# A change to a kernel

A Trainium2 kernel in raw Bass. Each change is traced through the code before it is run; then its result is given, and at the end why.

## The inputs

From the reference program:

~~~python
kernel_name = 'mk_conv_preact_d4_conv_nchw32_r2_b2d618'
~~~

The reference program's inputs, by name, type and shape:

~~~text
x: float32 [4, 32, 256, 256]
L0_conv_weight: float32 [32, 32, 3, 3]
L0_conv_bias: float32 [32]
L1_conv_weights1: float32 [32, 32, 32, 32]
L1_conv_weights2: float32 [32, 32, 32, 32]
L2_conv_conv_w: float32 [32, 32]
L2_conv_conv_b: float32 [32]
L3_conv_conv_w: float32 [1152, 201]
L3_conv_bn_gamma: float32 [1152]
L3_conv_bn_beta: float32 [1152]
L3_conv_bn_mean: float32 [1152]
L3_conv_bn_var: float32 [1152]
~~~

## The kernel

This version passes the check below. Parts that the changes do not touch are left out, as marked.

~~~python
import itertools
from contextlib import ExitStack
import concourse.bass as bass
from concourse import mybir
ALU = mybir.AluOpType
ACT = mybir.ActivationFunctionType
AX = mybir.AxisListType
F32 = mybir.dt.float32
BF16 = mybir.dt.bfloat16
F32R = mybir.dt.float32r
ds = bass.ds
B, C, H, W = 4, 32, 256, 256
P = 128
HO, WO = H // 2, W // 2
PW = WO + 2
IMG_N = (HO + 2) * PW
MODES = 32
RT = 4
NT = HO // RT
TILE = RT * WO
NPOOL = 5
KW = 52
TAPS3 = 9
FEAT = C * 3
EPS = 1e-5
NCH, CR = 8, 16
CN = CR * WO
L1PE = NT + 8 + 4
NPAIR = NT // 2
RP = 2 * RT
NBLK = HO // RP
UN = RT * PW
OUTS = [16 * (NT // 4 - (k > 1)) for k in range(4)]
ARENA = 27968
LINKS = 46
ADDS = 8 + 7
NADDS = ADDS * NPAIR
NTWO = 3 * NPAIR
MIX_AT = (0, 1, 2, 3, 1, 0, 2, 4, 3, 5, 0, 1, 2, 4, 5, 3)
MIX_DONE = (1, 0, 2, 3, 5, 4, 6, 7, 9, 8, 10, 11, 13, 12, 15, 14)
MIX_DVE = (1, 5, 9, 13, 15)
MIX_POOL = (0, 2, 3, 4, 6, 7, 8, 10, 11, 12, 14)
L1ACT, L1DVE = NT // 2 + 7, NT // 2 + 1
GROUP_AT = (1, 2, 3, 5, 6, 8, 9, 11)
ACROSS_AT = (4, 7, 10, 12)
ACROSS_BANK = (0, 1, 7, 0)
FR = RT + 1
FN = FR * PW
NSH = 6
MXR = 3 * 3 * 3 * WO
MXI = MXR // 3
NW5 = 15
FIRST = (18, 19, 23)
NORM_ACT, NORM_POOL = (0, 1, 2, 3, 5), (4, 6, 7)
NGN = len(NORM_ACT) + 1
WAVES = ((0, 8), (8, 8), (16, 8), (24, 4))
HALF = 13
EARLY = 32
AHEAD = 2
MAXV = 127.0
MAGIC = 12582912.0
MAX_ROWS = [(i, jj) for i in range(3) for jj in range(3)]
CST = {}
# ... lines 64 to 68 left out
CST_N = _n
def shifts(radius, m, n):
    found = [(d, 2 * d + m - n + radius) for d in (-1, 0, 1)]
    found = [(d, k) for d, k in found if 0 <= k <= 2 * radius]
    return found[0][0], found[0][1], len(found)
def pool_adds(k, n):
    return n if k == 0 else 8 + n - (n >= 3)
def pool_windows(parity):
    return [(i * H // NPOOL - parity + 1) // 2 for i in range(NPOOL)]
def build(nc, x, w0, b0, w2, w2t, b2, mixw, w3a, w3b, bn, cst, out):
    with ExitStack() as ctx:
        def sb(name, n, dt=F32):
            return ctx.enter_context(nc.sbuf_tensor(name, [P, n], dt))
        def sem(name):
            return ctx.enter_context(nc.semaphore(name))
# ... lines 84 to 95 left out
        psum = ctx.enter_context(nc.psum_tensor("psum", [P, 8, 512], F32))
        SMALL_BANK = 6
        bn_dram = nc.dram_tensor("bn_dram", (2, 9 * P), F32, kind="Internal").ap()
        mx_dram = nc.dram_tensor("mx_dram", (HO + 1, MXR), F32, kind="Internal").ap()
        grid = img[:, :].rearrange("p (r w) -> p r w", w=PW)
        def rows(r, n, c=1, w=WO):
            return grid[:, ds(r, n), c:c + w]
        def tile4(ap):
            return ap.rearrange("p (r w) -> p r w", w=WO)
        def cs(name, p0=0, p1=P):
            return consts[p0:p1, CST[name][0]:CST[name][1]]
        def wk(off, n, p0=0, p1=P):
            return work[p0:p1, off:off + n]
        used = [0]
        def col(n=1):
            used[0] += n
            assert used[0] <= 288
            return small[:, used[0] - n:used[0]]
# ... lines 114 to 128 left out
        def wkr(off, n):
            return workr[:, off:off + n]
# ... lines 131 to 141 left out
        CONV_BANKS = (6, 7, 0, 1)
# ... lines 143 to 166 left out
        TERMS = ((3, (4, 5)), (1, (6, 7)), (0, (0, 2)), (2, (1, 3)))
        pairs = img[:, :].rearrange("p (t two w) -> p t two w", two=2, w=PW)
        def tap_parts(taps, radius, quads):
            ts = taps.rearrange("p (dy dx n o) -> p dy dx n o", dy=3, dx=3, n=4)
            for m2, m1, n2, n1 in itertools.product(range(2), repeat=4):
                if 2 * m2 + m1 in quads:
                    dy, ky, ny = shifts(radius, m1, n1)
                    dx, kx, nx = shifts(radius, m2, n2)
                    yield (ts[:, dy + 1:dy + 1 + ny, dx + 1:dx + 1 + nx, 2 * n2 + n1, :], slice(64 * m2 + 32 * m1, 64 * m2 + 32 * m1 + 32),
                           slice(ky, ky + 2 * ny - 1, 2), slice(kx, kx + 2 * nx - 1, 2))
# ... lines 177 to 180 left out
        def urow(t, i):
            return t[:, UN * i:UN * i + UN].rearrange("p (r w) -> p r w", w=PW)
        r_t = [wk(4 * 9 * PW * k, 4 * 9 * PW) for k in range(2)]
        a_t = [wk(9360 + 9 * PW * k, 9 * PW) for k in range(2)]
        b_t = [wk(11700 + 10 * PW * k, 10 * PW) for k in range(2)]
# ... lines 186 to 188 left out
        xp = [wkr(17924 + 2 * TILE * p, 2 * TILE) for p in range(2)]
# ... lines 190 to 194 left out
        mzq = mz.rearrange("p (m1 jj v w) -> p v m1 jj w", m1=2, jj=3, v=3)
# ... lines 196 to 204 left out
        s_mx0, s_tail, s_guard = sem("s_mx0"), sem("s_tail"), sem("s_guard")
# ... lines 206 to 212 left out
        s_w = [sem(f"s_mixw{k}") for k in range(6)]
        s_prodv, s_prod, s_mix, s_dup, s_ost, s_gz = sem("s_prodv"), sem("s_prod"), sem("s_mix"), sem("s_dup"), sem("s_ost"), sem("s_gz")
        s_inv, s_inva, s_invd, s_y1, s_x2 = sem("s_inv"), sem("s_inva"), sem("s_invd"), sem("s_y1"), sem("s_x2")
        s_pg, s_filt, s_fdiag, s_fsp, s_fbc, s_taps = (sem("s_pg"), sem("s_filt"), sem("s_fdiag"), sem("s_fsp"),
                                                       sem("s_fbc"), sem("s_taps"))
        s_conv2, s_x3, s_edge = sem("s_conv2"), sem("s_x3"), sem("s_edge")
        s_gn3, s_gn3p = sem("s_gn3"), sem("s_gn3p")
        s_mxp, s_mxr, s_mxz, s_mxd, s_mxe = sem("s_mxp"), sem("s_mxr"), sem("s_mxz"), sem("s_mxd"), sem("s_mxe")
        s_u, s_uh, s_ul, s_third, s_mid, s_sum2, s_sum1, s_clear, s_ones = (
            sem("s_u"), sem("s_uh"), sem("s_ul"), sem("s_third"), sem("s_mid"), sem("s_sum2"), sem("s_sum1"), sem("s_clear"), sem("s_ones"))
        s_ab3 = [sem(f"s_planes{k}") for k in range(2)]
        s_b0, s_gh, s_gl, s_shh, s_shl = (sem("s_shifted"), sem("s_gh"), sem("s_gl"), sem("s_shh"), sem("s_shl"))
# ... lines 225 to 231 left out
        s_held, s_res, s_ident = sem("s_held"), sem("s_res"), sem("s_ident")
        def hold(eng, s, value):
            eng.wait_ge(s, value)
            eng.sem_inc(s_held, 1)
        V, A, G, T = nc.vector, nc.scalar, nc.gpsimd, nc.tensor
        sbk = psum[:, SMALL_BANK, :]
        class Chain:
            def __init__(self, eng, s, base):
                self.eng, self.s, self.base, self.n = eng, s, base, 0
            def __call__(self, ins):
                self.n += 1
                ins.then_inc(self.s, 1)
                self.eng.wait_ge(self.s, self.base + self.n)
        def load_maxima(eng, t8, p):
            eng.dma_start(xp[p][64:91, :].bitcast(F32).rearrange("p (r w) -> p r w", w=WO),
                          mx_dram.rearrange("r (n w) -> n r w", w=WO)[:, ds(t8, RP), :]).then_inc(s_odd[p], 16)
        def swapped(d, h):
            return psum[:, (0, 1, 7, 6)[2 * h + d], 256 * h:256 * h + 256]
        def normalised(b, e):
            if e in NORM_POOL:
                return s_gn3p, b * len(NORM_POOL) + NORM_POOL.index(e) + 1
            return s_gn3, b * NGN + NORM_ACT.index(e) + 2
        def weights_in(b, c):
            k = MIX_AT[c]
            return s_w[k], 16 * (b * MIX_AT.count(k) + MIX_AT[:c + 1].count(k))
        def product(c):
            w4o = wr[MIX_AT[c]].rearrange("p (o m) -> p o m", o=4)
            return w4o, w4o, spec[:, 256 * (c // 4):256 * (c // 4) + 256].unsqueeze(1).to_broadcast([P, 4, 256])
        block = ctx.enter_context(nc.Block())
        @block.sync
        def _(sp):
# ... lines 263 to 277 left out
            for b in range(B):
                def load_chunk(b, e):
                    sp.wait_ge(s_res, b * NT + (4 * e + 4))
                    sp.dma_start(rows(1 + CR * e, CR),
                                 x[b, :, CN * e:CN * (e + 1)].rearrange("p (r w) -> p r w", w=WO)
                                 ).then_inc(s_x[e], 16)
                for e in range(3 if b else 0, NCH):
                    load_chunk(b, e)
                for k in range(4):
                    hold(sp, s_out[k], b * OUTS[k] + 1)
                hold(sp, s_tail, b * 32 + 16)
                sp.wait_ge(s_w5, 16 * NW5)
                def load_weights(c):
                    k = MIX_AT[c]
                    sp.dma_start(wr[k], mixw[:, 1024 * c:1024 * c + 1024]).then_inc(s_w[k], 16)
                def load_again(c):
                    before = max(d for d in range(c) if MIX_AT[d] == MIX_AT[c])
                    sp.wait_ge(s_mix, b * 16 + (MIX_DONE.index(before) + 1))
                    load_weights(c)
# ... lines 297 to 305 left out
                def load_planes(u8, k):
                    n9 = ds(u8 * PW, 9 * PW)
                    sp.dma_start(a_t[k][0:32, :], img[0:32, n9]).then_inc(s_ab3[k], 16)
                    sp.dma_start(b_t[k][0:32, PW:10 * PW], img[32:64, n9]).then_inc(s_ab3[k], 16)
                    sp.dma_start(a_t[k][64:128, :], img[0:64, n9]).then_inc(s_ab3[k], 16)
                    sp.dma_start(a_t[k][32:64, :], img[64:96, n9]).then_inc(s_ab3[k], 16)
                    sp.dma_start(b_t[k][32:64, PW:10 * PW], img[96:128, n9]).then_inc(s_ab3[k], 16)
                    sp.dma_start(b_t[k][64:128, PW:10 * PW], img[64:128, n9]).then_inc(s_ab3[k], 16)
                def load_pixels(u8, k):
                    for q in range(4):
                        for n in range(4):
                            sp.dma_start(r_t[k][32 * n:32 * n + 32, 9 * PW * q:9 * PW * (q + 1)],
                                         img[32 * q:32 * q + 32, ds(u8 * PW, 9 * PW)]).then_inc(s_inr[k], 16)
                def store(n):
                    hold(sp, s_acc, b * NADDS + (n // 2 * ADDS + pool_adds(n % 2, 8) + 8))
                    sp.dma_start(out[b, :, TILE * n:TILE * n + TILE], acc_t[n % 4]).then_inc(s_out[n % 4], 16)
                def load_next(i):
                    p = i % 2
                    if i < NPAIR - 2:
                        if i % 2 == 0:
                            hold(sp, *normalised(b, i // 2 + 1))
                        hold(sp, s_fmax, b * NT + (2 * i + 2))
                        load_planes(RP * (i + 2), p)
                    if i:
                        store(2 * i - 2)
                        store(2 * i - 1)
                    hold(sp, s_pd, b * (9 * NT) + (18 * i + 18))
                    if i == 0:
                        hold(sp, s_mxd, b * 64 + 64)
                    load_maxima(sp, RP * (i + 1), (p + 1) % 2)
                    load_pixels(RP * (i + 1), (p + 1) % 2)
                hold(sp, *normalised(b, 0))
                load_planes(0, 0)
                load_pixels(0, 0)
                hold(sp, s_ones, b * 2 + 2)
                hold(sp, s_mxd, b * 64 + 32)
                load_maxima(sp, 0, 0)
                load_planes(RP, 1)
                for i in range(NPAIR - 1):
                    load_next(i)
                    if b + 1 < B and i in (10, 12, 14):
                        load_chunk(b + 1, i // 2 - 5)
                store(NT - 4)
                store(NT - 3)
                for p in range(2):
                    hold(sp, s_ab3[p], b * (96 * (NPAIR // 2)) + 96 * (NPAIR // 2))
                    hold(sp, s_inr[p], b * (256 * (NPAIR // 2)) + 256 * (NPAIR // 2))
            for k in range(4):
                sp.wait_ge(s_out[k], B * OUTS[k] + 1)
            sp.wait_ge(s_tail, 16 + B * 32)
        @block.tensor
        def _(pe):
            def bank(n):
                return psum[:, n, :]
            def image_row(r):
                return img[:, r * PW + 1:r * PW + 1 + WO]
            pe.wait_ge(s_const, 16 * 8)
            pe.wait_ge(s_mom0, 1)
# ... lines 364 to 368 left out
            def group_stats(b, g):
                pe.wait_ge(s_gnin, b * 3 + (g + 1))
                T.matmul(sbk[:, 0:2], cs("group"), mv, start=True, stop=True).then_inc(s_gnps, 1)
            def keep_clock(n, k):
                for _ in range(n):
                    T.matmul(bank(k), taps0[:, 0:P], taps0[:, 0:512], start=True, stop=True)
            for b in range(B):
                with pe.Fori(0, NCH) as e:
                    for v in range(4):
                        if v == 0:
                            pe.wait_ge(s_q, b * (NCH + 1) + e + 1)
                        if v == 3:
                            pe.wait_ge(s_q, b * (NCH + 1) + e + 2)
                        if v >= 2 and b:
                            pe.wait_ge(s_pd, b * (9 * NT) + 11 + v)
                        pe.wait_ge(s_x1, b * NT + e * 4 + (v + 1))
# ... lines 385 to 391 left out
                for g in range(NT):
# ... lines 393 to 396 left out
                    mm.then_inc(s_l1pe, 1)
                keep_clock(4, 0)
                dw = cs("dftw").rearrange("p (m f) -> p m f", m=2)
                hc = cs("dfth").rearrange("p (m s k) -> p m s k", m=2, s=2)
                av = dft_a.rearrange("p (m c s l) -> p m c s l", m=2, c=C, s=2)
                def across_rows(q):
                    pe.wait_ge(s_l1act, b * L1ACT + (NT // 2 + 1 + 2 * q))
                    if q == 0:
                        pe.wait_ge(s_l1dve, b * L1DVE + (NT // 2 + 1))
                    if q == 3:
                        pe.wait_ge(s_spec, b * 4 + 1)
                    for m1 in range(2):
                        for s in range(2):
                            mm = T.matmul(bank(ACROSS_BANK[q])[:, 0:256], hc[:, m1, s, :], av[:, m1, 8 * q:8 * q + 8, s, :],
                                          start=(m1 + s == 0), stop=(m1 + s == 2))
                    mm.then_inc(s_l1pe, 1)
# ... lines 413 to 437 left out
                def across_halves(q, h):
                    for d in range(2):
                        mm = T.matmul(swapped(d, h), cs("twice")[:, P * d:P * d + P],
                                      mixed[q][:, 256 * h:256 * h + 256], start=(q == 0), stop=(q == 3))
                    return mm
                keep_clock(4, 2)
                pe.wait_ge(s_spec, b * 4 + 4)
                for q in range(3):
                    pe.wait_ge(s_mix, b * 16 + (4 * q + 4))
                    for h in range(2):
                        across_halves(q, h)
                keep_clock(6, 2)
                for h in range(2):
                    pe.wait_ge(s_mix, b * 16 + (2 * h + 14))
                    across_halves(3, h).then_inc(s_dup, 1)
                for g in range(16):
                    if g % 4 == 0:
# ... lines 455 to 462 left out
                    mm.then_inc(s_inv, 1)
                keep_clock(6, 0)
                pe.wait_ge(s_inva, b * 16 + 16)
                pe.wait_ge(s_invd, b * 16 + 16)
                for g in range(NT):
                    if g >= 4:
                        pe.wait_ge(s_x2, b * NT + (g - 3))
                    for r in range(RT):
                        mm = T.matmul(bank(2 + g % 4)[:, P * r:P * r + P], gsp[:, RT * g + r, :], cs("idftw"),
                                      start=True, stop=True)
                    mm.then_inc(s_y1, 1)
                keep_clock(32, 0)
                group_stats(b, 1)
                keep_clock(18, 0)
                pe.wait_ge(s_pg, b + 1)
                T.matmul(sbk[:, 0:25], w2r[:, :], pg, start=True, stop=True)
                T.matmul(sbk[:, 32:33], w2r[:, :], pb, start=True, stop=True).then_inc(s_filt, 1)
                keep_clock(5, 0)
                pe.wait_ge(s_fdiag, b + 1)
                for at, n in ((0, 512), (512, 288)):
                    mm = T.matmul(bank(4 + at // 512)[:, 0:n], w2c[0:C, :], fdiag[0:C, at:at + n], start=True, stop=True)
                mm.then_inc(s_fsp, 1)
                keep_clock(20, 0)
                with pe.Fori(0, NBLK // 2) as j:
                    for p in range(2):
                        for i, (slot, banks) in enumerate(TERMS):
                            if p == 0:
                                pe.wait_ge(s_taps, b * 4 + (i + 1))
                            if i % 2 == 0:
                                pe.wait_ge(s_ul, b * (2 * NBLK) + j * 4 + (2 * p + i // 2 + 5))
                            if i == 0:
                                pe.wait_ge(s_mid, b * (2 * NBLK) + j * 4 + (2 * p + 2))
                            if i == 2:
                                pe.wait_ge(s_x3, b * (2 * NBLK) + j * 4 + (2 * p + 2))
                            for dx in range(3):
                                for n, (wt, part) in enumerate(((taps2h, uh[p]), (taps2h, ul[p]), (taps2l, uh[p]))):
                                    at = P * (3 * slot + dx)
                                    mm = T.matmul(bank(banks[p]), wt[:, at:at + P], urow(part, i)[:, :, dx:dx + WO],
                                                  start=(dx + n == 0), stop=(dx + n == 4))
                            mm.then_inc(s_conv2, 1)
                pe.wait_ge(s_mid, b * (2 * NBLK) + 2 * NBLK + 2)
                keep_clock(12, 4)
                group_stats(b, 2)
                keep_clock(14, 4)
                for g in range(NT):
                    if g == 0:
# ... lines 509 to 519 left out
                    mm.then_inc(s_mxp, 1)
                keep_clock(5, 0)
                pe.wait_ge(s_mxr, b * NT + NT)
                for q in range(4):
                    mm = T.transpose(bank(5)[:, P * q:P * q + P], mxt[:, P * q:P * q + P], cs("ident"))
                mm.then_inc(s_mxp, 1)
                def features(j, v):
                    p, k = divmod(v, 2)
                    hi, lo = (t[k].rearrange("p (r w) -> p r w", w=PW)[:, 1:FR, 1:WO + 1] for t in (gh, gl))
                    pe.wait_ge(s_gl, b * NT + j * 4 + (v + 1))
                    pe.wait_ge(s_shh, b * (4 * NT) + j * 16 + (4 * v + 4))
                    pe.wait_ge(s_shl, b * (2 * NT) + j * 8 + (2 * v + 2))
                    return ((0, hi, P), (0, lo, P), (1, hi, P), (2, ys[k], P), (3, xs[p][k], 93))
                def product(m, n, terms, parts):
                    for i in parts:
                        wt, ft, kr = terms[i]
                        mm = T.matmul(bank(m % 6), w5[wt][0:kr, P * n:P * n + P], ft[0:kr], start=(i == 0), stop=(i == 4))
                    return mm
                def tile(j, v, first=False):
                    terms = features(j, v)
                    if v % 2 == 0:
                        pe.wait_ge(s_odd[v // 2], b * (16 * NT // 4) + j * 16 + 16)
                    for n in range(9):
                        m = 9 * v + n
                        if first and m == 5:
                            pe.wait_ge(s_mxz, b * 8 + 8)
                            pe.wait_ge(s_mxl, b * 4 + 4)
                        pe.wait_ge(s_pd, b * (9 * NT) + j * 36 + (m + 13))
                        product(m, n, terms, range(5)).then_inc(s_y3, 1)
# ... lines 549 to 555 left out
        def _(act):
# ... lines 557 to 575 left out
            def root(b, g):
                act.wait_ge(s_ve, b * 3 + (g + 1))
                A.activation(sd, ve, ACT.Sqrt, scale=-1.0).then_inc(s_sd, 1)
            for b in range(B):
# ... lines 580 to 582 left out
                def to_grid(e):
                    act.wait_ge(s_x[e], b * 16 + 16)
                    if e >= 2:
                        act.wait_ge(s_q, b * (NCH + 1) + (e - 1))
                    A.activation(tile4(ybuf[e % 2]), rows(1 + CR * e, CR), ACT.Identity,
                                 bias=o0[:, b:b + 1], scale=a0[:, b:b + 1]).then_inc(s_y, 1)
                def add_bias(e):
                    chunk = rows(1 + CR * e, CR)
                    A.activation(chunk, chunk, ACT.Identity, bias=b0c, scale=1.0).then_inc(s_xb, 1)
                def squares0(e):
                    act.wait_ge(s_x1, b * NT + (4 * e + 8))
                    if b + e:
                        act.wait_ge(s_sq0, b * NCH + e)
                    A.activation(tile4(sqjunk), rows(1 + CR * e, CR), ACT.Square, accum_out=sq2[:, 8 + e:9 + e]).then_inc(s_sq0, 1)
# ... lines 597 to 625 left out
                def sums1(n, t0, tiles):
                    act.wait_ge(s_x2, b * NT + (t0 + tiles))
                    src = rows(RT * t0 + 1, RT * tiles)
                    dst = unused[:, 0:TILE * tiles].rearrange("p (r w) -> p r w", w=WO)
                    act.wait_ge(s_sum1, b * 9 + (n + 1))
                    A.activation(dst, src, ACT.Square, accum_out=sq2[:, n + 7:n + 8]).then_inc(s_sum1, 1)
                even, odd = pool_windows(0), pool_windows(1)
                def side_columns(g):
                    t0, tiles = WAVES[g]
                    n, step = RT * tiles, odd[3] - odd[1]
                    if g:
                        act.wait_ge(s_unfold, b * 20 + (5 * g - 1))
                    for p0, p1, at, slot in ((0, P, even[1] + 2 * HALF - 2, HALF - 1), (0, 64, odd[1] + KW // 2, HALF), (64, P, odd[1], HALF)):
                        A.copy(odd_folds[p0:p1, :, 0:n, slot],
                               grid[p0:p1, RT * t0 + 1:RT * t0 + 1 + n, 1 + at:2 + at + step:step].rearrange("p r l -> p l r")
                               ).then_inc(s_side, 1)
# ... lines 642 to 648 left out
                def high2(j, p, free=True):
                    for h in range(2):
                        act.wait_ge(s_u, b * (4 * NBLK) + j * 8 + (4 * p + 2 * h + 2))
                        if free:
                            act.wait_ge(s_conv2, b * (4 * NBLK) + j * 8 + (4 * p + 2 * h - 6))
                        half = slice(2 * UN * h, 2 * UN * h + 2 * UN)
                        A.activation(uh[p][:, half], ut[p][:, half], ACT.Identity, scale=(0.5 if h == 0 else 1.0)
                                     ).then_inc(s_uh, 1)
                def copy_third(j, p):
                    blk = 2 * j + p
                    act.wait_ge(s_conv2, b * (4 * NBLK) + (4 * blk + 2))
                    act.wait_ge(s_mid, b * (2 * NBLK) + (2 * blk + 4))
                    A.copy(third, psum[:, 6 + p, :]).then_inc(s_third, 1)
                def squares(blk):
                    act.wait_ge(s_edge, b * NBLK + (blk + 1))
                    act.wait_ge(s_sum2, b * (2 * NBLK) + 2 * blk + 1)
                    A.activation(unused[:, 0:2 * TILE].rearrange("p (r w) -> p r w", w=WO), rows(8 * blk + 1, RP), ACT.Square,
                                 accum_out=sq2[:, blk:blk + 1]).then_inc(s_sum2, 2)
                def sums(j, p):
                    blk = 2 * j + p
                    act.wait_ge(s_edge, b * NBLK + (blk + 1))
                    r8 = rows(8 * blk + 1, RP)
                    act.wait_ge(s_sum2, b * (2 * NBLK) + 2 * blk + 1)
                    A.activation(unused[:, 0:2 * TILE].rearrange("p (r w) -> p r w", w=WO), r8, ACT.Identity,
                                 accum_out=sm2[:, ds(blk, 1)]).then_inc(s_sum2, 1)
                    act.wait_ge(s_sum2, b * (2 * NBLK) + 2 * blk + 2)
                    A.activation(unused[:, 0:2 * TILE].rearrange("p (r w) -> p r w", w=WO), r8, ACT.Square,
                                 accum_out=sq2[:, ds(blk, 1)]).then_inc(s_sum2, 1)
# ... lines 677 to 703 left out
                def normalise(r0, n):
                    A.activation(rows(r0, n), rows(r0, n), ACT.Identity, bias=nmr, scale=rstd).then_inc(s_gn3, 1)
                def record(mq, r1):
                    for v in (0, 2):
                        A.copy(mzq[0:r1, v, :, 1:3, :], mq[0:r1]).then_inc(s_mxz, 1)
                        A.copy(mzq[0:r1, v, :, 0, 1:WO], mq[0:r1, :, 1, 0:WO - 1]).then_inc(s_mxz, 1)
                def write_record(r0, r1, turn):
                    act.wait_ge(s_mxz, b * 8 + 4 * turn)
                    act.wait_ge(s_mxl, b * 4 + 2 * turn)
                    act.wait_ge(s_guard, b * 3 + 3)
                    act.dma_start(mx_dram[r0:r1, MXI:MXR], mz[r0:r1, :].bitcast(F32)).then_inc(s_mxd, 16)
                    act.dma_start(mx_dram[r0 + 1:r1 + 1, 0:MXI], mz[r0:r1, MXI:2 * MXI].bitcast(F32)).then_inc(s_mxd, 16)
                def shifted(j, p, k):
                    act.wait_ge(s_ab3[p], b * (96 * (NPAIR // 2)) + j * 96 + 96)
                    act.wait_ge(s_gl, b * NT + j * 4 + (2 * p + k))
                    at = RT * k * PW
                    A.copy(fps[0:64, :], b_t[p][0:64, at:at + FN]).then_inc(s_b0, 1)
                    A.copy(fps[64:128, :], b_t[p][64:128, PW + at - 1:PW + at - 1 + FN]).then_inc(s_b0, 1)
                def high(j, p, k, free=True):
                    act.wait_ge(s_fmax, b * NT + j * 4 + (2 * p + k + 1))
                    if free:
                        act.wait_ge(s_y3, b * (9 * NT) + j * 36 + (18 * p + 9 * k - 9))
                    A.copy(gh[k], fps).then_inc(s_gh, 1)
                def sides(t):
                    g = t.bitcast(F32).rearrange("p (r w) -> p r w", w=PW)
                    return g[32:64, 1:FR, 0:WO], g[96:128, 0:RT, 1:WO + 1]
                def side_high(j, p, k):
                    act.wait_ge(s_gh, b * NT + j * 4 + (2 * p + k + 1))
                    left, up = sides(gh[k])
                    for dst in (xs[p][k], ys[k]):
                        A.copy(tile4(dst[0:32, :]), left).then_inc(s_shh, 1)
                        A.copy(tile4(dst[32:64, :]), up).then_inc(s_shh, 1)
                def side_low(j, p, k):
                    act.wait_ge(s_gl, b * NT + j * 4 + (2 * p + k + 1))
                    left, up = sides(gl[k])
                    A.copy(tile4(ys[k][64:96, :]), left).then_inc(s_shl, 1)
                    A.copy(tile4(ys[k][96:128, :]), up).then_inc(s_shl, 1)
                def restore(j, v):
                    act.wait_ge(s_out[v % 4], b * OUTS[v % 4] + j * 16 + (16 * (v // 4) + 1))
                    A.activation(tile4(acc_t[v % 4]), rows(j * (4 * RT) + (v * RT + 1), RT),
                                 ACT.Identity, bias=mom[:, 0:1], scale=std).then_inc(s_res, 1)
# ... lines 745 to 748 left out
                act.wait_ge(s_tail, b * 32 + 16)
                act.wait_ge(s_guard, b * 3 + 3)
                shifted(0, 0, 0)
                act.wait_ge(s_mxe, b + 1)
# ... lines 753 to 788 left out
        def _(pool):
# ... lines 790 to 819 left out
                                   ).then_inc(s_w5, 16)
            pool.wait_ge(s_tail, 16)
            for f, kr in ((0, FEAT + TAPS3 + 1), (1, FEAT)):
                pool.wait_ge(s_parts, f + 1)
                G.tensor_tensor(w3_lo[f][0:kr, :], w3_raw[f][0:kr, :], w3_hi[f][0:kr, :].bitcast(F32), ALU.subtract
                                ).then_inc(s_w3, 1)
            pool.wait_ge(s_w3, 4)
            assemble()
            for b in range(B):
                for c in MIX_POOL:
                    pool.wait_ge(s_spec, b * 4 + (c // 4 + 1))
                    pool.wait_ge(*weights_in(b, c))
                    G.tensor_tensor(*product(c), ALU.mult).then_inc(s_prod, 1)
                def transform(j, p, apart=False):
                    e0, e1 = (pairs[:, ds(j * 8 + (4 * p + d), RT), 0, :] for d in range(2))
                    o0, o1 = (pairs[:, ds(j * 8 + (4 * p + d), RT), 1, :] for d in range(2))
                    for i, (x0, x1, op) in enumerate(((o0, e1, ALU.add), (e1, o0, ALU.subtract),
                                                      (e0, e1, ALU.subtract), (o1, o0, ALU.subtract))):
                        if i % 2 == 0:
                            hold(pool, s_ul, b * (2 * NBLK) + j * 4 + (2 * p + i // 2 + 1))
                        G.tensor_tensor(urow(ut[p], i), x0, x1, op).then_inc(s_u, 1)
                        if apart:
                            hold(pool, s_u, b * (4 * NBLK) + (4 * p + i + 1))
                even, odd = pool_windows(0), pool_windows(1)
                hold(pool, s_x2, b * NT + 5)
                G.memset(taps2[:, 0:9 * P], 0.0).then_inc(s_clear, 1)
                for g, (t0, tiles) in enumerate(WAVES):
                    r0, n = RT * t0 + 1, RT * tiles
                    hold(pool, s_x2, b * NT + t0 + tiles)
                    for l in range(5):
                        w = HALF - l % 2
                        if g:
                            hold(pool, s_unfold, b * 20 + (5 * g - 5 + l + 1))
                        left, right = (grid[:, r0:r0 + n, 1 + at:1 + at + w] for at in (even[l], even[l] + w))
                        G.tensor_tensor(folded[l][:, 0:n, 0:w], left, right, ALU.add).then_inc(s_fold, 1)
                transform(0, 0, apart=True)
                hold(pool, s_fdiag, b + 1)
                transform(0, 1, apart=True)
                hold(pool, s_x2, b * NT + NT)
                with pool.Fori(1, NBLK // 2) as j:
                    for p in range(2):
                        transform(j, p)
                hold(pool, s_rstd, b + 1)
                for e in NORM_POOL:
                    G.tensor_scalar(rows(1 + CR * e, CR), rows(1 + CR * e, CR), rstd, nmr, ALU.mult, ALU.add).then_inc(s_gn3p, 1)
                with pool.Fori(0, NT // 4) as j:
                    for v in range(4):
                        p, k = divmod(v, 2)
                        for n in range(1, 9):
                            if k == 1 and n == 3:
                                continue
                            if n == 1:
                                pool.wait_ge(s_two, b * NTWO + j * 6 + (3 * p + k + 4))
                                pool.wait_ge(s_res, b * NT + j * 4 + (NT + v + 1))
                            else:
                                if k == 1 and n == 4:
                                    pool.wait_ge(s_two, b * NTWO + j * 6 + (3 * p + 6))
                                else:
                                    pool.wait_ge(s_pd, b * (9 * NT) + j * 36 + (9 * v + n + 19))
                                pool.wait_ge(s_acc, b * NADDS + j * (2 * ADDS) + (p * ADDS + pool_adds(k, n) + 7))
                            G.tensor_tensor(acc_t[v], acc_t[v], pd_t[(9 * v + n) % 6], ALU.add).then_inc(s_acc, 1)
                for v in (2, 3):
                    pool.wait_ge(s_acc, b * NADDS + (NADDS - ADDS + pool_adds(v % 2, 8) + 8))
                    pool.dma_start(out[b, :, (NT - 4 + v) * TILE:(NT - 3 + v) * TILE], acc_t[v]).then_inc(s_tail, 16)
        @block.vector
        def _(v):
# ... lines 886 to 892 left out
            def rsqrt(link, r, var, root, t):
                link(V.reciprocal(r, root))
                link(V.tensor_tensor(t, r, r, ALU.mult))
                link(V.tensor_tensor(t, t, var, ALU.mult))
                link(V.tensor_scalar(t, t, -0.5, 1.5, ALU.mult, ALU.add))
                link(V.tensor_tensor(r, r, t, ALU.mult))
# ... lines 899 to 918 left out
            def by_batch(ap):
                return ap.rearrange("p (b i) -> p b i", i=4)
# ... lines 921 to 960 left out
            for b in range(B):
                link = Chain(v, s_link, b * LINKS)
                def norm_start(g):
                    if g < 2:
                        link(V.tensor_reduce(mv[:, 0:1], bnst[:, 0:NT], AX.X, ALU.add))
                        if g == 0:
                            v.wait_ge(s_sq0, b * NCH + NCH)
                        V.tensor_reduce(mv[:, 1:2], sq2[:, 8 - g:17], AX.X, ALU.add).then_inc(s_gnin, 1)
                    else:
                        V.tensor_reduce(mv, small_sums, AX.X, ALU.add).then_inc(s_gnin, 1)
                def norm_var(g):
                    v.wait_ge(s_gnps, b * 3 + (g + 1))
                    link(V.tensor_copy(mom, sbk[:, 0:2]))
                    link(V.scalar_tensor_tensor(out=tmp1, in0=mom[:, 0:1], scalar=mom[:, 0:1], in1=mom[:, 1:2],
                                                op0=ALU.mult, op1=ALU.subtract))
                    V.tensor_scalar(ve, tmp1, 4.0, -4.0 * EPS, ALU.mult, ALU.min).then_inc(s_ve, 1)
                def norm_root(g):
                    v.wait_ge(s_sd, b * 3 + (g + 1))
                    link(V.reciprocal(nmr, sd))
                    link(V.scalar_tensor_tensor(out=tmp1, in0=nmr, scalar=nmr[:, 0:1], in1=ve, op0=ALU.mult, op1=ALU.mult))
                    link(V.scalar_tensor_tensor(out=rstd, in0=tmp1, scalar=3.0, in1=nmr, op0=ALU.add, op1=ALU.mult))
                def group_norm(g):
                    norm_start(g)
                    norm_var(g)
                    norm_root(g)
                V.memset(qgrid[:, (HO + 1 if b else 0):HO + 2:HO + 1, :], 0.0)
                V.memset(qgrid[:, (1 + AHEAD * CR if b else 1):HO + 1, 0:PW:PW - 1], 0.0)
                def quantise(e, b=b):
                    v.wait_ge(s_y, b * NCH + (e + 1))
                    V.tensor_scalar(ybuf[e % 2], ybuf[e % 2], MAXV, -MAXV, ALU.min, ALU.max).then_inc(s_clip, 1)
                    v.wait_ge(s_clip, b * NCH + (e + 1))
                    V.tensor_scalar(qgrid[:, 1 + CR * e:1 + CR * (e + 1), 1:WO + 1], tile4(ybuf[e % 2]),
                                    MAGIC, MAGIC, ALU.add, ALU.subtract).then_inc(s_q, 1)
                for e in range(0 if b else 3):
                    quantise(e)
                for e in range(NCH):
                    v.wait_ge(s_xb, b * NCH + (e + 1))
                    for n in range(4 * e, 4 * e + 4):
                        r = rows(n * RT + 1, RT)
                        v.wait_ge(s_conv0, b * NT + (n + 1))
                        V.scalar_tensor_tensor(out=r, in0=tile4(psum[:, CONV_BANKS[n % 4], :]), scalar=cscale, in1=r,
                                               op0=ALU.mult, op1=ALU.add, accum_out=bnst[:, n:n + 1]).then_inc(s_x1, 1)
                    if b and e == 0:
                        quantise(AHEAD)
                    if e + 3 < NCH:
                        quantise(e + 3)
                        if e + 3 == NCH - 1:
                            v.sem_inc(s_q, 1)
                hold(v, s_acc, b * NADDS + 8)
                hold(v, s_w5, 16 * NW5)
                with v.Fori(0, NT // 4) as j:
                    for k in range(2):
# ... lines 1013 to 1025 left out
                def spectrum(q):
                    v.wait_ge(s_l1pe, b * L1PE + (NT + ACROSS_AT[q]))
                    sp3 = spec[:, 256 * q:256 * q + 256].rearrange("p (l c) -> p c l", c=8)
                    link(V.tensor_tensor(sp3, psum[:, ACROSS_BANK[q], 0:256].rearrange("p (c l) -> p c l", l=MODES),
                                         rrow[:, 8 * q:8 * q + 8].unsqueeze(2).to_broadcast([P, 8, MODES]), ALU.mult))
                    V.tensor_tensor(sp3[:, :, 0], sp3[:, :, 0], rrow[:, C + 8 * q:C + 8 * q + 8], ALU.subtract
                                    ).then_inc(s_spec, 1)
                for n, c in enumerate(MIX_DONE):
                    if n in (0, 3, 7, 11):
                        spectrum((n + 1) // 4)
                    if c in MIX_DVE:
                        v.wait_ge(s_spec, b * 4 + (c // 4 + 1))
                        v.wait_ge(*weights_in(b, c))
                        V.tensor_tensor(*product(c), ALU.mult).then_inc(s_prodv, 1)
                        v.wait_ge(s_prodv, b * len(MIX_DVE) + (MIX_DVE.index(c) + 1))
                    else:
                        v.wait_ge(s_prod, b * len(MIX_POOL) + (MIX_POOL.index(c) + 1))
                    V.tensor_reduce(mixed[c // 4][:, 128 * (c % 4):128 * (c % 4) + 128],
                                    wr[MIX_AT[c]].rearrange("p (n i) -> p n i", i=8), AX.X, ALU.add).then_inc(s_mix, 1)
                v.wait_ge(s_dup, b * 2 + 2)
                for d in range(2):
                    for h in range(2):
                        V.tensor_tensor(
                            ostack[:, 2048 * d + 1024 * h:2048 * d + 1024 * h + 1024].rearrange("p (o v l) -> p o v l", v=4, l=MODES),
                            swapped(d, h).rearrange("p (o l) -> p o l", l=MODES).unsqueeze(2)
                            .to_broadcast([P, 8, 4, MODES]),
                            cs("phase").rearrange("p (v l) -> p v l", v=4).unsqueeze(1).to_broadcast([P, 8, 4, MODES]),
                            ALU.mult).then_inc(s_ost, 1)
                v.wait_ge(s_gz, b * 2 + 2)
                for g in range(16):
                    v.wait_ge(s_inv, b * 16 + (g + 1))
                    V.tensor_copy(gsp[64:128, :, 64:128].rearrange("p r (m o) -> p o m r", m=2)[:, 2 * g:2 * g + 2, :, :],
                                  psum[64:128, 2 + g % 4, :].rearrange("p (o m r) -> p o m r", o=2, m=2)
                                  ).then_inc(s_invd, 1)
                even, odd = pool_windows(0), pool_windows(1)
                wins = win.rearrange("p (l r) -> p l r", r=HO)
                def add_wave(t):
                    r = rows(RT * t + 1, RT)
                    v.wait_ge(s_y1, b * NT + (t + 1))
                    V.scalar_tensor_tensor(out=r, in0=tile4(psum[:, 2 + t % 4, :]), scalar=1.0, in1=r, op0=ALU.mult, op1=ALU.add,
                                           accum_out=bnst[:, t:t + 1]).then_inc(s_x2, 1)
                def unfold(g, l):
                    t0, tiles = WAVES[g]
                    if l % 2:
                        v.wait_ge(s_side, b * 12 + (3 * g + 3))
                    v.wait_ge(s_fold, b * 20 + (5 * g + l + 1))
                    V.tensor_reduce(wins[:, l, RT * t0:RT * (t0 + tiles)], folded[l][:, 0:RT * tiles, :], AX.X, ALU.add
                                    ).then_inc(s_unfold, 1)
# ... lines 1074 to 1090 left out
                def pool_height(q, kk, h0):
                    return V.tensor_reduce(p25[q, 5 * kk:5 * kk + 5], wins[q, :, h0:h0 + KW // 2], AX.X, ALU.add)
# ... lines 1093 to 1104 left out
                def low2(j, p, halves=(0, 1)):
                    for h in halves:
                        hi, lo, t = (x[p][:, 2 * UN * h:2 * UN * h + 2 * UN] for x in (uh, ul, ut))
                        v.wait_ge(s_uh, b * (2 * NBLK) + (4 * j + 2 * p + h + 1))
                        if h == 0:
                            V.scalar_tensor_tensor(out=lo, in0=t, scalar=0.5, in1=hi.bitcast(F32),
                                                   op0=ALU.mult, op1=ALU.subtract).then_inc(s_ul, 1)
                        else:
                            V.tensor_tensor(lo, t, hi.bitcast(F32), ALU.subtract).then_inc(s_ul, 1)
                v.wait_ge(s_filt, b + 1)
                link(V.tensor_scalar(filt, sbk[:, 0:25], b2c, None, ALU.add))
                V.tensor_tensor(fdiag[0:C, :].rearrange("p (k o) -> p k o", o=C),
                                filt[0:C, :].unsqueeze(2).to_broadcast([C, 25, C]),
                                cs("ident", 0, C)[:, 0:C].unsqueeze(1).to_broadcast([C, 25, C]), ALU.mult
                                ).then_inc(s_fdiag, 1)
                low2(0, 0, halves=(0,))
                link(V.tensor_scalar(bp, sbk[:, 32:33], b2c, -1.0, ALU.subtract, ALU.mult))
# ... lines 1122 to 1131 left out
                def split_taps(k):
                    link(V.tensor_copy(hi[k], raw[k]))
                    V.tensor_tensor(lo[k], raw[k], hi[k].bitcast(F32), ALU.subtract).then_inc(s_taps, 1)
                link(V.tensor_tensor(tapsum, raw[0], raw[2], ALU.add))
                link(V.tensor_tensor(raw[3], tapsum, raw[1], ALU.add))
# ... lines 1137 to 1171 left out
                add_conv2(0, 0, first=True)
                low2(1, 0)
                add_conv2(0, 1)
                with v.Fori(1, NBLK // 2 - 1) as j:
                    low2(j, 1)
                    add_conv2(j, 0)
                    low2(j + 1, 0)
                    add_conv2(j, 1)
                low2(NBLK // 2 - 1, 1)
                add_conv2(NBLK // 2 - 1, 0)
                add_conv2(NBLK // 2 - 1, 1, last=True)
                v.wait_ge(s_edge, b * NBLK + NBLK)
                link(V.tensor_reduce(sm2[:, 15:16], rows(HO - RP + 1, RP), AX.XY, ALU.add))
                v.wait_ge(s_sum2, b * (2 * NBLK) + (2 * NBLK + 1))
                group_norm(2)
                V.scalar_tensor_tensor(out=nmr, in0=mom[:, 0:1], scalar=-1.0, in1=rstd, op0=ALU.mult, op1=ALU.mult
                                       ).then_inc(s_rstd, 1)
                V.scalar_tensor_tensor(out=std, in0=ve, scalar=-0.25, in1=rstd, op0=ALU.mult, op1=ALU.mult)
                for k in range(2):
                    V.memset(b_t[k][:, 0:PW], 0.0).then_inc(s_guard, 1)
                    V.memset(xp[k][64:96, :].bitcast(F32), 1.0).then_inc(s_ones, 1)
                V.memset(mzq.bitcast(F32)[:, :, :, 0, 0:1], 0.0).then_inc(s_guard, 1)
                mx_rq = mxt.rearrange("p (q r) -> p r q", q=4)
                def record_low(mq, r1, turn):
                    v.wait_ge(s_mxz, b * 8 + 4 * turn)
                    V.tensor_tensor(mzq[0:r1, 1, :, 1:3, :], mq[0:r1], mzq[0:r1, 0, :, 1:3, :].bitcast(F32), ALU.subtract
                                    ).then_inc(s_mxl, 1)
                    V.tensor_tensor(mzq[0:r1, 1, :, 0, 1:WO], mq[0:r1, :, 1, 0:WO - 1],
                                    mzq[0:r1, 0, :, 0, 1:WO].bitcast(F32), ALU.subtract).then_inc(s_mxl, 1)
                def front(j, p, k, step):
                    base = b * NT + j * 4 + 2 * p + k
                    at = RT * k * PW
                    if step == 0:
                        v.wait_ge(s_b0, b * (2 * NT) + j * 8 + (4 * p + 2 * k + 2))
                        V.tensor_tensor(fps, fps, b_t[p][:, PW + at:PW + at + FN], ALU.max).then_inc(s_half, 1)
                    if step == 1:
                        v.wait_ge(s_half, base + 1)
                        V.tensor_tensor(fps, fps, a_t[p][:, at:at + FN], ALU.max).then_inc(s_fmax, 1)
                    if step == 2:
                        v.wait_ge(s_gh, base + 1)
                        V.tensor_tensor(gl[k], fps, gh[k].bitcast(F32), ALU.subtract).then_inc(s_gl, 1)
# ... lines 1213 to 1221 left out
                def pair(j, p, more=True, first=False, ahead=False):
                    rv = r_t[p].rearrange("p (q r w) -> p q r w", q=4, w=PW)
                    v.wait_ge(s_inr[p], b * (128 * NPAIR) + j * 256 + 256)
                    for m in range(18):
# ... lines 1226 to 1248 left out
                        jn, pn = (j, 1) if p == 0 else (j + 1, 0)
                        if m == 1 and not first:
                            front(j, p, 1, 2)
                        if more and m in (4, 6, 9):
                            front(jn, pn, 0, (4, 6, 9).index(m))
                        if more and m in (13, 15):
                            front(jn, pn, 1, (13, 15).index(m))
                        if ahead and m == 2:
                            V.memset(qgrid[:, 0:1, :], 0.0)
                            V.memset(qgrid[:, 1:1 + AHEAD * CR, 0:PW:PW - 1], 0.0)
                        if ahead and m in (9, 15):
                            quantise((9, 15).index(m), b + 1)
                front(0, 0, 1, 0)
# ... lines 1262 to 1270 left out
                pair(NPAIR // 2 - 1, 1, more=False, ahead=(b + 1 < B))
                hold(v, s_pd, b * (9 * NT) + (9 * NT + 18))
                assert link.n == LINKS, link.n
def _tables():
    import numpy as np
    t = np.zeros((P, CST_N), np.float64)
    def put(name, a):
        t[0:a.shape[0], CST[name][0]:CST[name][1]] = a
# ... lines 1279 to 1294 left out
    put("phase", np.concatenate([np.tile(even, (64, 1)), np.tile(odd, (64, 1))]))
# ... lines 1296 to 1298 left out
    put("idftw", np.tile(np.concatenate([np.cos(a), np.sin(a)]), (2, 1)))
# ... lines 1300 to 1324 left out
def kernel(x, L0_conv_weight, L0_conv_bias, L1_conv_weights1, L1_conv_weights2, L2_conv_conv_w, L2_conv_conv_b,
# ... lines 1326 to 1329 left out
    def tiled(a, n):
        return np.tile(np.asarray(a), n)
    xj = np.asarray(x).reshape(B, C, HO, 2, WO, 2).transpose(0, 5, 3, 1, 2, 4).reshape(B, P, HO * WO)
    w0 = np.tile(np.asarray(L0_conv_weight).transpose(1, 2, 3, 0).reshape(C, 9 * C), (4, 1))
    w2 = np.tile(np.asarray(L2_conv_conv_w).transpose(1, 0), (4, 4))
    w2t = np.tile(np.asarray(L2_conv_conv_w), (1, 4))
    b0 = np.tile(np.asarray(L0_conv_bias).reshape(C, 1), (4, 1))
    b2 = np.tile(np.asarray(L2_conv_conv_b).reshape(C, 1), (4, 1))
    mw = np.concatenate([np.asarray(L1_conv_weights1), np.asarray(L1_conv_weights2)], 2)
    mw = mw.reshape(4, 8, 2, 16, 2 * MODES, MODES).transpose(2, 4, 0, 3, 5, 1).reshape(P, 16 * C * MODES)
    def columns(a):
        return a.reshape(a.shape[0], C, TAPS3, 2, 2).transpose(0, 2, 4, 3, 1).reshape(a.shape[0], -1)
# ... lines 1342 to 1350 left out
    for name, a in ins.items():
        a = np.ascontiguousarray(a)
        arrays[f"in_{name}"] = a
        args.append(nc.dram_tensor(f"in_{name}", a.shape, mybir.dt.from_np(a.dtype), kind="ExternalInput").ap())
    args.append(nc.dram_tensor("out_x", (B, P, HO * WO), F32, kind="ExternalOutput").ap())
# ... lines 1356 to 1359 left out
~~~

## The check

Each version is built for the chip and then run in the instruction-level simulator with its race detector on. The run must end, and the outputs must be finite and agree with the reference within bounds. A version can fail by a data race, a semaphore race, a deadlock, NaN or inf, wrong values, a read of memory that it has not written, or a refusal by the build. The simulator fills memory that was never written with NaN and refuses most reads of bytes that still belong to an earlier tile.

## Change 1, to the kernel above

~~~diff
--- before.py
+++ after.py
@@ -482,7 +482,7 @@
                 for at, n in ((0, 512), (512, 288)):
                     mm = T.matmul(bank(4 + at // 512)[:, 0:n], w2c[0:C, :], fdiag[0:C, at:at + n], start=True, stop=True)
                 mm.then_inc(s_fsp, 1)
-                keep_clock(20, 0)
+                keep_clock(27, 0)
                 with pe.Fori(0, NBLK // 2) as j:
                     for p in range(2):
                         for i, (slot, banks) in enumerate(TERMS):
@@ -835,6 +835,8 @@
                     o0, o1 = (pairs[:, ds(j * 8 + (4 * p + d), RT), 1, :] for d in range(2))
                     for i, (x0, x1, op) in enumerate(((o0, e1, ALU.add), (e1, o0, ALU.subtract),
                                                       (e0, e1, ALU.subtract), (o1, o0, ALU.subtract))):
+                        if apart and p == 1 and i == 2:
+                            hold(pool, s_fdiag, b + 1)
                         if i % 2 == 0:
                             hold(pool, s_ul, b * (2 * NBLK) + j * 4 + (2 * p + i // 2 + 1))
                         G.tensor_tensor(urow(ut[p], i), x0, x1, op).then_inc(s_u, 1)
@@ -853,15 +855,22 @@
                         left, right = (grid[:, r0:r0 + n, 1 + at:1 + at + w] for at in (even[l], even[l] + w))
                         G.tensor_tensor(folded[l][:, 0:n, 0:w], left, right, ALU.add).then_inc(s_fold, 1)
                 transform(0, 0, apart=True)
-                hold(pool, s_fdiag, b + 1)
                 transform(0, 1, apart=True)
                 hold(pool, s_x2, b * NT + NT)
+                hold(pool, s_taps, b * 4 + 4)
                 with pool.Fori(1, NBLK // 2) as j:
                     for p in range(2):
                         transform(j, p)
                 hold(pool, s_rstd, b + 1)
                 for e in NORM_POOL:
                     G.tensor_scalar(rows(1 + CR * e, CR), rows(1 + CR * e, CR), rstd, nmr, ALU.mult, ALU.add).then_inc(s_gn3p, 1)
+                G.memset(mzq.bitcast(F32)[:, :, :, 0, 0:1], 0.0).then_inc(s_guard, 1)
+                for k in range(2):
+                    G.memset(b_t[k][:, 0:PW], 0.0).then_inc(s_guard, 1)
+                hold(pool, s_guard, b * 3 + 3)
+                for k in range(2):
+                    G.memset(xp[k][64:96, :].bitcast(F32), 1.0).then_inc(s_ones, 1)
+                    hold(pool, s_ones, b * 2 + k + 1)
                 with pool.Fori(0, NT // 4) as j:
                     for v in range(4):
                         p, k = divmod(v, 2)
@@ -1042,9 +1051,11 @@
                         v.wait_ge(s_prod, b * len(MIX_POOL) + (MIX_POOL.index(c) + 1))
                     V.tensor_reduce(mixed[c // 4][:, 128 * (c % 4):128 * (c % 4) + 128],
                                     wr[MIX_AT[c]].rearrange("p (n i) -> p n i", i=8), AX.X, ALU.add).then_inc(s_mix, 1)
-                v.wait_ge(s_dup, b * 2 + 2)
+                v.wait_ge(s_dup, b * 2 + 1)
                 for d in range(2):
                     for h in range(2):
+                        if (d, h) == (0, 1):
+                            v.wait_ge(s_dup, b * 2 + 2)
                         V.tensor_tensor(
                             ostack[:, 2048 * d + 1024 * h:2048 * d + 1024 * h + 1024].rearrange("p (o v l) -> p o v l", v=4, l=MODES),
                             swapped(d, h).rearrange("p (o l) -> p o l", l=MODES).unsqueeze(2)
@@ -1187,10 +1198,6 @@
                 V.scalar_tensor_tensor(out=nmr, in0=mom[:, 0:1], scalar=-1.0, in1=rstd, op0=ALU.mult, op1=ALU.mult
                                        ).then_inc(s_rstd, 1)
                 V.scalar_tensor_tensor(out=std, in0=ve, scalar=-0.25, in1=rstd, op0=ALU.mult, op1=ALU.mult)
-                for k in range(2):
-                    V.memset(b_t[k][:, 0:PW], 0.0).then_inc(s_guard, 1)
-                    V.memset(xp[k][64:96, :].bitcast(F32), 1.0).then_inc(s_ones, 1)
-                V.memset(mzq.bitcast(F32)[:, :, :, 0, 0:1], 0.0).then_inc(s_guard, 1)
                 mx_rq = mxt.rearrange("p (q r) -> p r q", q=4)
                 def record_low(mq, r1, turn):
                     v.wait_ge(s_mxz, b * 8 + 4 * turn)
~~~

### Trace

1. The hunks, in order.
- H1: PE `keep_clock(20, 0)` becomes 27; bank 0, `taps0`.
- H2: Pool `transform` gains `hold(pool, s_fdiag, b + 1)` at `p == 1, i == 2`; `ut[1]`, `s_held`.
- H3a: the `s_fdiag` hold between the two `apart` transforms goes; `hold(pool, s_taps, b * 4 + 4)` is added before the Pool loop.
- H3b: five memsets arrive on Pool after the `NORM_POOL` ops; `mzq`, `b_t[k][:, 0:PW]`, `xp[k][64:96]`, `s_guard`, `s_ones`.
- H4: the DVE wait on `s_dup` is split into 1 and 2; `swapped(d, h)`, banks 0, 1, 7, 6.
- H5: the same five memsets leave DVE.

2. H1. The seven extra matmuls write bank 0 after `mm.then_inc(s_fsp, 1)`. Bank 0 is `swapped(0, 0)`, read by DVE before its `s_invd` increments, and PE has passed `s_invd >= b*16+16`. Later, bank 0 is `TERMS[2]` banks `(0, 2)` at p = 0, which are matmuls; the Trainium skill (PSUM — Partial Sum Buffer) states that matmuls start and complete in program order. No semaphore is touched and no edge changes.

3. H4, banks. The index is `2*h + d` into `(0, 1, 7, 6)`: (d0,h0) is bank 0 columns 0:256, (d1,h0) bank 1 columns 0:256, (d0,h1) bank 7 columns 256:512, (d1,h1) bank 6 columns 256:512. PE ends with `across_halves(3, h).then_inc(s_dup, 1)`, on the d = 1 matmul. For b = 0, value 1 means banks 0 and 1 are complete, value 2 adds banks 7 and 6. DVE reads in the order (0,0), (0,1), (1,0), (1,1). Read (0,0) of bank 0 follows `s_dup >= 1`; the other three follow `s_dup >= 2`. For b = 3 the values are 7 and 8, the eighth increment being the last.

4. Does PE touch bank 0 while DVE reads it early? In the newly opened window PE runs only `across_halves(3, 1)`, banks 7 and 6. After that increment the situation equals the old one. The four banks are distinct, so no collision arises in PSUM.

5. Does the early write to `ostack[:, 0:1024]` hit SBUF still in use? In the window, `across_halves(3, 1)` reads `cs("twice")` and `mixed[3][:, 256:512]`. The DVE's own last reduces are `MIX_DONE` entries 15 and 14, reading `wr[3]` and `wr[5]` and writing `mixed[3]` columns 384:512 and 256:384. `s_dup >= 1` covers only `s_mix >= 14` (h = 0 waits on `2*h + 14`), while the old wait covered 16. So the write is no longer semaphore-ordered after reduces 15 and 16, nor after the PE read of the upper half of `mixed[3]`. It matters only if `ostack[:, 0:1024]` overlaps `wr[3]`, `wr[5]` or `mixed[3]`. Those offsets are left out, so the overlap cannot be decided. Both waits are met by PE increments from one queue, so neither is ambiguous.

6. H2 and H3a, counts. Pool increments `s_u` four times per transform as before; the `apart` holds stay `4*p + i + 1`, 5..8 for p = 1. `s_fdiag` gets one DVE increment per image; the hold moves from before row 0 of `ut[1]` to before row 2. Rows 0 and 1, elements 0:1040 (`UN` = 4·130 = 520), are now written before the `fdiag` product completes. The question is whether they alias `pg`, `pb`, `filt`, `fdiag` or `wins`. The definitions of `ut` and those buffers are left out. The inputs `pairs[:, 4:9]` are image rows 8..17, covered by the `s_x2` holds of the wave loop, the last being 28 tiles.

7. Can the moved hold deadlock? DVE increments `s_fdiag` after `s_filt`, and before `low2(0, 0, halves=(0,))`. Pool's `s_ul` holds for p = 1 are 3 and 4, against 1 and 2 for p = 0. These would need `low2` results if `s_ul` started at 0; PE waits `2*p + i//2 + 5` for the first `low2`, so the first increment brings 5 and the base is 4. Both holds pass at once for b = 0; for b = 1 they are 35 and 36, the total after image 0 (4 + 32). The hold only moves later, so no cycle is added.

8. The new `s_taps` hold. PE waits `b*4 + (i + 1)`, i = 0..3, so each image gives four increments and `b*4 + 4` is reached (4, then 16 for b = 3). Does the fourth `split_taps` need Pool's `transform(1, 0)`? The printed order puts `split_taps` work before `add_conv2(0, 0, first=True)` and `low2(1, 0)`, and `low2(1, 0)` is the first DVE user of `transform(1, 0)`. `low2(0, ·)` needs only `s_u` up to 8, which Pool issues before the hold. `s_clear` comes earlier on Pool. The calls themselves are left out; the printed lines show no cycle.

9. H3b and H5, counts. `s_guard` still gets three increments and `s_ones` two per image, now all from Pool. ACT waits `s_guard >= b*3 + 3` before `shifted(0, 0, 0)` and in `write_record`; SP holds `s_ones >= b*2 + 2` before `load_maxima(sp, 0, 0)` overwrites `xp[0][64:91]`. All printed waits on `s_guard` are for full counts, so the changed order among the guards is harmless. The removed DVE block contained no waits. All targets are SBUF, and the partition start 64 is quadrant-aligned; GpSimd memset of SBUF is a listed operation.

10. What orders the memsets after earlier users of those bytes? On DVE they followed `group_norm(2)` and the `s_rstd` op. On Pool they follow `hold(pool, s_rstd, b + 1)`. That increment comes after `s_edge >= b*NBLK + NBLK`, `s_sum2` and the `s_gnps` and `s_sd` waits, so conv2 reads of `uh`, `ul` and ACT's `unused` writes are covered. Pool's own `ut` writes were consumed through `s_u`, `s_uh`, `s_ul` before conv2 ended. For b > 0 the previous image's readers of `b_t`, `xp` and `mz` lie before DVE's `hold(v, s_pd, …)`, which precedes `s_rstd`. The one DVE op lost as predecessor writes `std`, a small column.

11. Neighbours on Pool. The Trainium skill (GPSIMD Engine Reference) warns that consecutive Pool instructions are no barrier between cores. The `NORM_POOL` ops write `img` rows, not `work`. `b_t[0][:, 0:130]` is 11700:11830 and `b_t[1][:, 0:130]` is 13000:13130; `xp` is 17924:18948 and 18948:19972 of `workr`. `load_planes` writes `b_t` from `PW` upward, disjoint from the guards. The guards are completed by `hold(pool, s_guard, b*3 + 3)` before the `xp` writes, and each `xp` write is completed by its `s_ones` hold (1, 2; 7, 8 for b = 3) before the add loop. These holds are met by Pool's own increments.

12. Who relied on DVE order after the `mzq` memset? `record_low` writes `mzq[0:r1, 1, :, 1:3, :]` and `[…, 0, 1:WO]`, and `record` writes the same ranges for v = 0, 2. The memset writes jj = 0, column 0 only, so these are disjoint. The DMA reader waits on `s_guard`. DVE's `front` reads `b_t[p]` from `PW + at`, after `s_b0`, which follows ACT's guard wait. PE reads `xs[p][k]` to row 93 after `s_odd[p]`; `s_odd[0]` follows the `s_ones` hold on SP, and `load_maxima` for p = 1 is issued later on that queue.

13. Weighing. No printed line shows a certain fault. The riskiest new access visible is the early DVE read of bank 0, closed by `v.wait_ge(s_dup, b * 2 + 1)` with PE confined to banks 7 and 6. The Pool memsets are closed by `hold(pool, s_rstd, b + 1)`. Two possible races remain, resting on offsets left out: `ut[1]` rows 0–1 before `s_fdiag`, and `ostack[:, 0:1024]` before `s_mix` 16. If either overlaps, the failure would be a data race. The forecast is a pass, with moderate confidence.

Verdict before the run: it passes the check (chance of passing: 60 in 100).

### Result

The version passed the check.

## Why change 1 passed

A near version failed with a data race:

~~~text
RaceCondition: Serialization hazard (Pool instruction with Q7 core 4 writing SBUF partitions 64-79 then Pool instruction with Q7 core 0 writing SBUF partitions 64-79): the earlier instruction is Pool instruction #133 and engine Pool is only synchronized with Pool instructions through #127 when the current instruction issues; two Q7 cores both reading, or both writing, the same 16 SBUF partitions at the same time can corrupt data and hang the Pool engine (seen on trn2 hardware). Make the Pool engine wait for the earlier instruction's completion before it issues the current one.
Earlier instruction:
[cut]
~~~

From that version to this one:

~~~diff
--- before.py
+++ after.py
@@ -868,5 +868,8 @@
                 for k in range(2):
                     G.memset(b_t[k][:, 0:PW], 0.0).then_inc(s_guard, 1)
+                hold(pool, s_guard, b * 3 + 3)
+                for k in range(2):
                     G.memset(xp[k][64:96, :].bitcast(F32), 1.0).then_inc(s_ones, 1)
+                    hold(pool, s_ones, b * 2 + k + 1)
                 with pool.Fori(0, NT // 4) as j:
                     for v in range(4):
~~~

The most fragile place is the block of five memsets moved from VectorE to Pool, which mixes start partitions. The `b_t[k][:, 0:PW]` memsets start at partition 0 (`wk` defaults to `p0=0, p1=P`), so Q7 core 4 writes partitions 64-79. The `mzq` memset likely starts there too; the definition of `mz` is left out. `xp[k][64:96, :]` starts at partition 64, and since cores are counted from the operand's start partition, core 0 writes 64-79.

The rule comes from the message: two different cores must not both write, or both read, the same 16 partitions unless the earlier instruction has completed. It names partitions, not byte ranges. The Trainium skill (GPSIMD Engine Reference) supports the premise that consecutive Pool instructions do not order the cores.

In the near version `G.memset(xp[k][64:96, :]...)` directly followed the `b_t[k]` memset with no hold. Core 0 therefore met an unfinished start-0 write by core 4. The message is cut before it shows the earlier instruction, #133; it is likely one of the start-0 Pool writes issued after `hold(pool, s_rstd, b + 1)`.

`hold(pool, s_guard, b * 3 + 3)` waits for the three guard memsets before any `xp` write. `hold(pool, s_ones, b * 2 + k + 1)` likely serves the reverse switch, back to the start-0 `acc_t` adds; that removal alone is not run. On VectorE in the original kernel no Q7 cores were involved.

On a chip. No chip run of this version is shown, and a pass in the simulator leaves that open.

The trace in hindsight. The counts and offsets hold. One claim does not stand as written: step 13 says the Pool memsets are closed by `hold(pool, s_rstd, b + 1)`. That hold orders them only after earlier users of the bytes. The near version does not differ in that line and still failed; the holds added around the `xp` memsets closed the hazard.

Step 11 decided it, citing `hold(pool, s_guard, b*3 + 3)` and the `s_ones` holds (1, 2; 7, 8 for b = 3). It argued from byte ranges and did not work out the core shift at start 64. Step 9 closed that start as "quadrant-aligned". Step 13 ranked the early bank 0 read as riskiest.

Steps 5, 6 and 8 rested on left-out offsets and calls; step 7 inferred the `s_ul` base of 4. The pass settles, for the simulator, both open races (`ostack[:, 0:1024]`, `ut[1]` rows 0–1) and the `s_taps` cycle doubt.

To carry over. When instructions move onto Pool, list the start partition of each consecutive Pool operand. Where it changes, as from 0 to 64 and back, check for a wait on the earlier instruction's completion semaphore, even if the bytes are disjoint.
